# A change to a kernel

A Trainium2 kernel in Tile for eight cores. Each change is traced through the code before it is run; then its result is given, and at the end why.

## The inputs

From the reference program:

~~~python
kernel_name = 'mk_seq_postln_d1_jaxref_r8_6734e9'
~~~

The reference program's inputs, by name, type and shape, before any split over the cores:

~~~text
L0_attn_x: bfloat16 [8, 256, 128]
L0_attn_Wq: bfloat16 [128, 128]
L0_attn_bq: bfloat16 [128]
L0_attn_Wk: bfloat16 [128, 8]
L0_attn_bk: bfloat16 [8]
L0_attn_Wv: bfloat16 [128, 8]
L0_attn_bv: bfloat16 [8]
L0_attn_Wo: bfloat16 [128, 128]
L0_attn_bo: bfloat16 [128]
L0_ffn_g1: bfloat16 [128]
L0_ffn_g2: bfloat16 [128]
L0_ffn_wq: bfloat16 [128, 1024]
L0_ffn_wk: bfloat16 [128, 256]
L0_ffn_wv: bfloat16 [128, 256]
L0_ffn_wo: bfloat16 [1024, 128]
L0_ffn_router_w: bfloat16 [128, 8]
L0_ffn_router_b: bfloat16 [8]
L0_ffn_w1: bfloat16 [8, 128, 256]
L0_ffn_w2: bfloat16 [8, 128, 256]
L0_ffn_w3: bfloat16 [8, 256, 128]
~~~

## The kernel

This version passes the check below. Parts that the changes do not touch are left out, as marked.

~~~python
import numpy as np
import concourse.bass as bass
import concourse.tile as tile
from concourse import mybir
F32 = mybir.dt.float32
F32R = mybir.dt.float32r
BF = mybir.dt.bfloat16
U32 = mybir.dt.uint32
ALU = mybir.AluOpType
ACTF = mybir.ActivationFunctionType
AX = mybir.AxisListType
def input_shard_spec():
    return {"L0_attn_x": (("core_a", "core_b", "hbm"), None, None)}
def _tables():
    t = np.arange(256, dtype=np.float32)
    fr = (1.0 / 10000.0 ** (np.arange(0, 8, 2, dtype=np.float32) / np.float32(8))).astype(np.float32)
    ang = (t[:, None] * fr[None, :]).astype(np.float32)
    s1, c1 = np.sin(ang), np.cos(ang)
    C1 = np.concatenate([c1, -c1], 1).reshape(2, 128, 8).transpose(1, 0, 2).reshape(128, 16)
    S1 = np.concatenate([s1, s1], 1).reshape(2, 128, 8).transpose(1, 0, 2).reshape(128, 16)
    th = (10000.0 ** (-np.arange(0, 64, 2, dtype=np.float32) / 64)).astype(np.float32)
    tk = np.outer(t, th).astype(np.float32)
    c2, s2 = np.cos(tk).T, np.sin(tk).T
    C2 = np.concatenate([c2, c2, c2, c2], 0)
    S2 = np.concatenate([-s2, s2, -s2, s2], 0)
    iota = np.tile(np.arange(8, dtype=np.float32)[None], (128, 1))
    return np.ascontiguousarray(np.concatenate([C1, S1, iota], 1).astype(np.float32)), np.ascontiguousarray(
        np.concatenate([C2, S2], 1).astype(np.float32)
    )
def kernel(tc, ins, outs):
    nc = tc.nc
    out = outs[0]
    A = {k[8:]: v for k, v in ins.items() if k.startswith("L0_attn_")}
# ... lines 34 to 36 left out
    ropec_d = nc.inline_tensor(ropec, name="ropec")
    rmask_d = nc.inline_tensor(np.tril(np.ones((8, 8), np.float32), -1), name="rmask")
    from contextlib import ExitStack
    PE, ACT, DVE, POOL = mybir.EngineType.PE, mybir.EngineType.Activation, mybir.EngineType.DVE, mybir.EngineType.Pool
    NV = 192
    with ExitStack() as es:
        cp = es.enter_context(tc.sbuf_pool(name="const", bufs=1))
        wk_ = es.enter_context(tc.sbuf_pool(name="work", bufs=1))
        ppool = es.enter_context(tc.sbuf_pool(name="pp", bufs=4))
        psS = es.enter_context(tc.psum_pool(name="psS", bufs=2))
        psm = es.enter_context(tc.psum_pool(name="psm", bufs=1))
        tiles = {}
        def T(shape, dt, name):
            if name not in tiles:
                tiles[name] = wk_.tile(shape, dt, name=name)
            return tiles[name]
        def bank(i, shape, dt=F32, name="sm"):
            return psm.tile(shape, dt, tag="b%d" % i, name="%s_b%d" % (name, i))
        es.enter_context(tc.manual_schedule(engines={PE, ACT, DVE, POOL}))
        warmt = cp.tile([128, 512], BF, name="warmt")
        nc.vector.memset(warmt[:], 0.0)
        wps = bank(3, [128, 512], name="warm")
        def warm(n, cols=512):
            for _ in range(n):
                nc.tensor.matmul(wps[:, 0:cols], lhsT=warmt[:, 0:128], rhs=warmt[:, 0:cols], start=True, stop=True)
        ball = cp.tile([1, 144], BF, name="ball")
        nc.gpsimd.dma_start(out=ball[:, 0:128], in_=A["bq"][:].unsqueeze(0))
        nc.gpsimd.dma_start(out=ball[:, 128:136], in_=A["bk"][:].unsqueeze(0))
        nc.gpsimd.dma_start(out=ball[:, 136:144], in_=A["bv"][:].unsqueeze(0))
        x_sb = cp.tile([128, 2, 128], BF, name="x_sb")
        nc.sync.dma_start(out=x_sb[:], in_=A["x"].rearrange("o (q p) c -> p (o q) c", p=128))
        wall = cp.tile([128, 144], BF, name="wall")
        nc.scalar.dma_start(out=wall[:, 0:128], in_=A["Wq"][:, :])
        nc.sync.dma_start(out=wall[:, 128:136], in_=A["Wk"][:, :])
        nc.scalar.dma_start(out=wall[:, 136:144], in_=A["Wv"][:, :])
        idf = cp.tile([128, 128], F32, name="idf")
        idb = cp.tile([128, 128], BF, name="idb")
        onesb = cp.tile([128, 128], BF, name="onesb")
        nc.vector.memset(idf[:], 0.0)
        nc.gpsimd.affine_select(out=idb[:], in_=idf[:], pattern=[[-1, 128]], compare_op=ALU.not_equal, fill=1.0, base=0, channel_multiplier=1)
        nc.gpsimd.affine_select(out=idf[:], in_=idf[:], pattern=[[-1, 128]], compare_op=ALU.not_equal, fill=1.0, base=0, channel_multiplier=1)
        nc.vector.memset(onesb[:], 1.0)
        sc_sb = cp.tile([128, 40], F32, name="sc_sb")
        nc.sync.dma_start(out=sc_sb[:], in_=smallc_d[:, :])
        C1 = sc_sb[:, 0:16].rearrange("p (q d) -> p q d", q=2)
        S1 = sc_sb[:, 16:32].rearrange("p (q d) -> p q d", q=2)
        iota = sc_sb[:, 32:40]
        wo1 = cp.tile([128, 128], BF, name="wo1")
        nc.sync.dma_start(out=wo1[:], in_=A["Wo"][:, :])
        bob = cp.tile([128, 128], BF, name="bob")
        nc.sync.dma_start(out=bob[:], in_=A["bo"][:].partition_broadcast(128))
        g1 = cp.tile([128, 1], BF, name="g1")
        nc.sync.dma_start(out=g1[:], in_=Fi["g1"][:].unsqueeze(1))
        wk2 = cp.tile([128, 256], BF, name="wk2")
        nc.sync.dma_start(out=wk2[:], in_=Fi["wk"][:, :])
        wq2 = cp.tile([128, 1024], BF, name="wq2")
        nc.sync.dma_start(out=wq2[:], in_=Fi["wq"][:, :])
        tab2 = cp.tile([128, 2, 256], F32, name="tab2")
        nc.sync.dma_start(out=tab2[:], in_=ropec_d[:, :].rearrange("p (a t) -> p a t", a=2))
        wv2 = cp.tile([128, 256], BF, name="wv2")
        nc.sync.dma_start(out=wv2[:], in_=Fi["wv"][:, :])
        wo2 = cp.tile([128, 8, 128], BF, name="wo2")
        nc.sync.dma_start(out=wo2[:], in_=Fi["wo"].rearrange("(k p) d -> p k d", p=128))
        g2 = cp.tile([128, 1], BF, name="g2")
        nc.sync.dma_start(out=g2[:], in_=Fi["g2"][:].unsqueeze(1))
        g2b16 = cp.tile([128, 128], BF, name="g2b16")
        g2b = cp.tile([128, 128], F32, name="g2b")
        nc.sync.dma_start(out=g2b16[:], in_=Fi["g2"][:].partition_broadcast(128))
        rw_b = cp.tile([128, 8], BF, name="rw_b")
        nc.sync.dma_start(out=rw_b[:], in_=Fi["router_w"][:, :])
        rbb = cp.tile([128, 8], BF, name="rbb")
        nc.sync.dma_start(out=rbb[:], in_=Fi["router_b"][:].partition_broadcast(128))
        pid = nc.sync.partition_id()
        rmask = cp.tile([1, 8], F32, name="rmask_sb")
        nc.sync.dma_start(out=rmask[:], in_=rmask_d[bass.ds(pid, 1), :])
        rmb = cp.tile([1, 8, 128], BF, name="rmb")
        w1 = cp.tile([128, 8, 256], BF, name="w1")
        nc.sync.dma_start(out=w1[:], in_=Fi["w1"].rearrange("e d h -> d e h"))
        w2 = cp.tile([128, 8, 256], BF, name="w2")
        nc.sync.dma_start(out=w2[:], in_=Fi["w2"].rearrange("e d h -> d e h"))
        w3 = cp.tile([128, 8, 2, 128], BF, name="w3")
        nc.sync.dma_start(out=w3[:], in_=Fi["w3"].rearrange("e (c p) d -> p e c d", p=128))
        utri = cp.tile([128, 128], BF, name="utri")
        ustr = cp.tile([128, 128], BF, name="ustr")
        nc.gpsimd.affine_select(out=utri[:], in_=onesb[:], pattern=[[1, 128]], compare_op=ALU.is_ge, fill=0.0, base=0, channel_multiplier=-1)
        nc.gpsimd.affine_select(out=ustr[:], in_=onesb[:], pattern=[[1, 128]], compare_op=ALU.is_gt, fill=0.0, base=0, channel_multiplier=-1)
        vst = wk_.tile([128, 2, NV], F32R, name="vst")
        vf = wk_.tile([128, 2, 8], F32, name="vf")
        nc.vector.memset(vst[:, :, 18:NV].bitcast(F32), 0.0)
        nc.vector.memset(vst[:, :, 16:18].bitcast(F32), 1.0)
        warm(4)
        xT = wk_.tile([128, 2, 128], BF, name="xT")
        pt = bank(0, [128, 2, 128], BF)
        for q in range(2):
            nc.tensor.transpose(pt[:, q, :], x_sb[:, q, :], idb[:])
        nc.vector.tensor_copy(xT[:], pt[:])
        R = wk_.tile([128, 17, 2, 8], F32, name="R")
        Rb = wk_.tile([128, 17, 2, 8], F32, name="Rb")
        pq = bank(1, [128, 2, 144])
        for q in range(2):
            nc.tensor.matmul(pq[:, q, :], lhsT=xT[:, q, :], rhs=wall[:], start=True, stop=False)
            nc.tensor.matmul(pq[:, q, :], lhsT=onesb[0:1, :], rhs=ball[:], start=False, stop=True)
        warm(5)
        qk = pq[:, :, 0:136].rearrange("p q (h d) -> p h q d", d=8)
        nc.vector.tensor_tensor(out=R[:], in0=qk, in1=C1.unsqueeze(1).to_broadcast([128, 17, 2, 8]), op=ALU.mult)
        for a in range(2):
            nc.vector.tensor_tensor(out=Rb[:, :, :, 4 * a : 4 * a + 4], in0=qk[:, :, :, 4 - 4 * a : 8 - 4 * a], in1=S1[:, :, 0:4].unsqueeze(1).to_broadcast([128, 17, 2, 4]), op=ALU.mult)
        nc.scalar.copy(vf[:], pq[:, :, 136:144])
        nc.vector.tensor_add(R[:], R[:], Rb[:])
        Q32 = wk_.tile([128, 4, 2, 4, 4, 8], BF, name="Q32")
        K32 = wk_.tile([128, 2, 4, 4, 8], BF, name="K32")
        rk = R[:, 16, :, :].unsqueeze(2).to_broadcast([128, 2, 8, 8])
        kv = K32[:].rearrange("p q c (b a) d -> p q (c b) a d", a=2)
        QT = wk_.tile([128, 4, 2, 128], BF, name="QT")
        KT = wk_.tile([128, 2, 128], BF, name="KT")
        def q_parts(j):
            h = slice(4 * j, 4 * j + 4)
            r = R[:, h].rearrange("p h q d -> p q h d").unsqueeze(3).to_broadcast([128, 2, 4, 2, 8])
            return r, [Q32[:, j, :, :, c : c + 2, :] for c in (0, 2)]
        def q_hi(j, copy):
            r, (hi, lo) = q_parts(j)
            copy(hi, r)
        def q_lo(j):
            r, (hi, lo) = q_parts(j)
            nc.vector.tensor_tensor(out=lo, in0=r, in1=hi, op=ALU.subtract)
        def q_turn(j, copy):
            pqt = bank(2 - j % 2, [128, 2, 128], BF, name="pqt")
            for q in range(2):
                nc.tensor.transpose(pqt[:, q, :], Q32[:, j, q].rearrange("p h a d -> p (h a d)"), idb[:])
            copy(QT[:, j], pqt[:])
        q_hi(0, nc.scalar.copy)
        q_hi(1, nc.scalar.copy)
        nc.vector.tensor_copy(kv[:, :, :, 0, :], rk)
        nc.vector.tensor_tensor(out=kv[:, :, :, 1, :], in0=rk, in1=kv[:, :, :, 0, :], op=ALU.subtract)
        pk = bank(0, [128, 2, 128], BF)
        for q in range(2):
            nc.tensor.transpose(pk[:, q, :], K32[:, q].rearrange("p c a d -> p (c a d)"), idb[:])
        q_lo(0)
        q_lo(1)
        nc.scalar.copy(KT[:], pk[:])
        q_turn(0, nc.vector.tensor_copy)
        q_turn(1, nc.vector.tensor_copy)
        warm(1)
        for j in (2, 3):
            q_hi(j, nc.vector.tensor_copy)
        for j in (2, 3):
            q_lo(j)
        nc.vector.tensor_copy(vst[:, :, 0:8], vf[:])
        nc.vector.tensor_tensor(out=vst[:, :, 8:16], in0=vf[:], in1=vst[:, :, 0:8].bitcast(F32), op=ALU.subtract)
        wq2s = cp.tile([128, 1024], BF, name="wq2s")
        wk2s = cp.tile([128, 256], BF, name="wk2s")
        g1f = cp.tile([128, 1], F32, name="g1f")
        wo1f = cp.tile([128, 128], F32, name="wo1f")
        nc.gpsimd.tensor_copy(wo1f[:], wo1[:])
        g2f = cp.tile([128, 1], F32, name="g2f")
        xb = wk_.tile([128, 2, 128], F32, name="xb")
        onesf = cp.tile([1, 128], F32, name="onesf")
        mhalf = cp.tile([128, 2, 1], F32, name="mhalf")
        v2h = wk_.tile([128, 2, 4, 66], BF, name="v2h")
        nc.vector.memset(v2h[:, :, :, 64:66], 1.0)
        v2r = wk_.tile([128, 2, 4, 66], F32R, name="v2r")
        nc.vector.memset(v2r[:, :, :, 64:66].bitcast(F32), 1.0)
        nc.vector.memset(mhalf[:], -0.5)
        nc.vector.memset(onesf[:], 1.0)
        def swap_copy(eng, dst, src, h, d):
            dv = dst.rearrange("p (h a d) -> p h a d", a=2, d=d)
            sv = src.rearrange("p (h a d) -> p h a d", a=2, d=d)
            eng.tensor_copy(dv[:, :, 0, :], sv[:, :, 1, :])
            eng.tensor_copy(dv[:, :, 1, :], sv[:, :, 0, :])
        R128 = float(np.sqrt(128.0))
        h2 = wk_.tile([128, 2, 128], F32, name="h2")
        iota1 = wk_.tile([128, 8], F32, name="iota1")
        ebase = cp.tile([128, 2, 1], F32, name="ebase")
        nc.vector.memset(ebase[:], float(np.e))
        one2 = cp.tile([128, 2, 1], F32, name="one2")
        mone2 = cp.tile([128, 2, 1], F32, name="mone2")
        o1 = wk_.tile([128, 2, 16, 8], F32, name="o1")
        o1w = wk_.tile([128, 2, 16, 16], F32, name="o1w")
        po = []
        poB = []
        rec1 = wk_.tile([128, 2, 16, 1], F32, name="rec1")
        def score_chunk(ps, lhs, rhs):
            for kb, lo, hi in ((0, 0, 256), (1, 256, 384)):
                for i in range(2):
                    nc.tensor.matmul(ps[:, i, lo:hi], lhsT=lhs(i, kb), rhs=rhs(i, kb), start=True, stop=True)
        def exp_mask(ps, scale, dt=F32R):
            P = ppool.tile([128, 2, 384], dt, name="P", tag="P")
            nc.scalar.activation(P[:], ps[:, :, 0:384], ACTF.Exp, scale=scale)
            for b in (0, 256):
                pv = P[:, :, b : b + 128]
                nc.gpsimd.affine_select(out=pv, in_=pv if dt == F32 else pv.bitcast(F32), pattern=[[0, 2], [1, 128]], compare_op=ALU.is_ge, fill=0.0, base=0, channel_multiplier=-1)
            return P
        def hi_bits(P):
            return P[:].bitcast(BF).rearrange("p i (t two) -> p i t two", two=2)[:, :, :, 1]
        def p_low(P):
            Pl = ppool.tile([128, 2, 384], BF, name="Pl", tag="Pl")
            nc.vector.tensor_tensor(out=Pl[:], in0=P[:], in1=hi_bits(P), op=ALU.subtract)
            return Pl
        vb = wk_.tile([128, 2, 64], BF, name="vb")
        nc.vector.memset(vb[:, :, 18:64], 0.0)
        nc.vector.memset(vb[:, :, 16:18], 1.0)
        nc.vector.tensor_copy(vb[:, :, 0:8], vf[:])
        nc.vector.tensor_tensor(out=vb[:, :, 8:16], in0=vf[:], in1=vb[:, :, 0:8], op=ALU.subtract)
        def norm1(q, h, pvs):
            nc.vector.reciprocal(rec1[:, q, h], pvs[..., 16:17])
            nc.vector.tensor_tensor(out=o1w[:, q, h], in0=pvs[..., 0:16], in1=rec1[:, q, h].to_broadcast(list(pvs.shape[:-1]) + [16]), op=ALU.mult)
        def pv_1(c, P):
            if c == 0:
                po.extend([bank(2, [128, 512], name="po"), bank(0, [128, 512], name="po")])
            if c == 5:
                poB.append(psS.tile([128, 2, 512], F32, tag="S", name="poB"))
            for i in range(2):
                if c < 5:
                    h = 2 * c + i
                    o_ = slice(18 * h, 18 * h + 64)
                    for n, w in enumerate((hi_bits(P), Pls[c])):
                        nc.tensor.matmul(po[0][:, o_], lhsT=w[:, i, 0:128], rhs=vb[:, 0, :], start=(n == 0), stop=(n == 1))
                    for n, w in enumerate((hi_bits(P), Pls[c])):
                        nc.tensor.matmul(po[1][:, o_], lhsT=w[:, i, 128:256], rhs=vb[:, 0, :], start=(n == 0), stop=False)
                        nc.tensor.matmul(po[1][:, o_], lhsT=w[:, i, 256:384], rhs=vb[:, 1, :], start=False, stop=(n == 1))
                else:
                    h = 2 * (c - 5) + i
                    o_ = slice(18 * h, 18 * h + NV)
                    nc.tensor.matmul(poB[0][:, 0, o_], lhsT=P[:, i, 0:128], rhs=vst[:, 0, :], start=True, stop=True)
                    nc.tensor.matmul(poB[0][:, 1, o_], lhsT=P[:, i, 128:256], rhs=vst[:, 0, :], start=True, stop=False)
                    nc.tensor.matmul(poB[0][:, 1, o_], lhsT=P[:, i, 256:384], rhs=vst[:, 1, :], start=False, stop=True)
            if c == 4:
                for q in range(2):
                    norm1(q, slice(0, 10), po[q][:, 0:180].rearrange("p (h d) -> p h d", d=18))
                for q in range(2):
                    nc.vector.tensor_tensor(out=o1[:, q, 0:10], in0=o1w[:, q, 0:10, 0:8], in1=o1w[:, q, 0:10, 8:16], op=ALU.add)
        Ps = {}
        Pls = {}
        for s in range(8 + 4):
            if s >= 4:
                pv_1(s - 4, Ps.pop(s - 4))
            if s < 8:
                ps = psS.tile([128, 2, 512], F32, tag="S", name="S")
                def lhs(i, kb, s=s):
                    r = 32 * ((2 * s + i) % 4)
                    return KT[r : r + 32, kb, :]
                def rhs(i, kb, s=s):
                    h = 2 * s + i
                    r = 32 * (h % 4)
                    return QT[r : r + 32, h // 4, kb:2, :].rearrange("p q t -> p (q t)")
                score_chunk(ps, lhs, rhs)
                Ps[s] = exp_mask(ps, float(1.0 / np.sqrt(8.0)), F32 if s < 5 else F32R)
            if s in (1, 2):
                q_turn(1 + s, nc.vector.tensor_copy)
            if s < 5:
                Pls[s] = p_low(Ps[s])
            if s < 3:
                warm(2)
            if s == 9:
                nc.vector.tensor_copy(g1f[:], g1[:])
                nc.vector.tensor_tensor(out=xb[:], in0=x_sb[:], in1=bob[:].unsqueeze(1).to_broadcast([128, 2, 128]), op=ALU.add)
        norm1(slice(0, 2), slice(10, 16), poB[0][:, :, 0:108].rearrange("p q (h d) -> p q h d", d=18))
        nc.vector.tensor_tensor(out=o1[:, :, 10:16], in0=o1w[:, :, 10:16, 0:8], in1=o1w[:, :, 10:16, 8:16], op=ALU.add)
        warm(3)
        def late_constants():
            nc.gpsimd.tensor_scalar(out=g2f[:], in0=g2[:], scalar1=R128, scalar2=None, op0=ALU.mult)
            nc.gpsimd.tensor_scalar(out=g2b[:], in0=g2b16[:], scalar1=R128, scalar2=None, op0=ALU.mult)
            nc.gpsimd.tensor_scalar(out=iota1[:], in0=iota, scalar1=1.0, scalar2=None, op0=ALU.add)
            nc.gpsimd.memset(one2[:], 1.0)
            nc.gpsimd.memset(mone2[:], -1.0)
            nc.gpsimd.tensor_copy(rmb[:], rmask[:].unsqueeze(2).to_broadcast([1, 8, 128]))
        def rsqrt(dst, src):
            nc.gpsimd.tensor_tensor(out=dst, in0=src, in1=mhalf[:], op=ALU.pow)
        tab2s = wk_.tile([128, 2, 256], F32, name="tab2s")
        def mid1(fast):
# ... lines 307 to 311 left out
            for q in range(2):
                nc.tensor.transpose(pots[q][:], o1[:, q].rearrange("p h d -> p (h d)"), idf[:])
                (nc.vector.tensor_copy if q == 0 else nc.scalar.copy)(o1T[:, q], pots[q][:])
            pas = [bank(0, [128, 128]), bank(1, [128, 128])]
            for q in range(2):
                nc.tensor.matmul(pas[q][:], lhsT=o1T[:, q, :], rhs=wo1f[:], start=True, stop=True)
            if fast:
                swap_copy(nc.vector, wk2s[:], wk2[:], 4, 32)
                swap_copy(nc.vector, wq2s[:], wq2[:], 16, 32)
                warm(4)
            for q in range(2):
                nc.vector.tensor_tensor(out=h1[:, q], in0=pas[q][:], in1=xb[:, q], op=ALU.add)
# ... lines 324 to 346 left out
            for q in range(2):
                nc.tensor.transpose(msb[:, 128 * q : 128 * q + 128], ms1[:, q, :].to_broadcast([128, 128]), idf[:])
            nc.vector.tensor_tensor(out=tab2s[:], in0=tab2[:], in1=msb[:].unsqueeze(1).to_broadcast([128, 2, 256]), op=ALU.mult)
            return h1, mv1, rs1, x1, x1p, xnh, xnl, ms1
        h1, mv1, rs1, x1, x1p, xnh, xnl, ms1 = mid1(True)
        xh = xnh[:].rearrange("p q t -> p (q t)")
        xl = xnl[:].rearrange("p q t -> p (q t)")
        v2l = wk_.tile([128, 2, 4, 64], BF, name="v2l")
        pab = [None]
        def proj(wp, wsw, pr=None):
            if pr is None:
                pr = bank(0, [128, 2, 256], name="proj")[:]
            proj_half(pr, wp, wsw, 0)
            proj_half(pr, wp, wsw, 1)
            return pr
        def proj_half(pr, wp, wsw, n):
            for a, w in enumerate((wp, wsw)):
                nc.tensor.matmul(pr[:, a, :], lhsT=w, rhs=(xh, xl)[n], start=(n == 0 and a == 0), stop=(n == 1), skip_group_check=True)
        def rope2(pr, dst, eng=nc.vector):
            ab = ppool.tile([128, 2, 256], F32, name="ab", tag="ab")
            nc.vector.tensor_tensor(out=ab[:], in0=pr, in1=tab2s[:], op=ALU.mult)
            eng.tensor_tensor(out=dst, in0=ab[:, 0, :], in1=ab[:, 1, :], op=ALU.add)
        def wcols(w, c):
            return w[:, 128 * c : 128 * c + 128]
        k2T = wk_.tile([128, 2, 256], F32, name="k2T")
        q2T = wk_.tile([128, 8, 256], F32, name="q2T")
        o2 = wk_.tile([128, 2, 16, 64], F32, name="o2")
        rec2 = wk_.tile([128, 2, 16, 1], F32, name="rec2")
        oTh = wk_.tile([128, 8, 256], BF, name="oTh")
        oTl = wk_.tile([128, 8, 256], BF, name="oTl")
        nm1 = wk_.tile([128, 2, 1], F32, name="nm1")
        x1c = wk_.tile([128, 2, 129], F32, name="x1c")
        nc.gpsimd.memset(x1c[:, :, 128:129], float(np.sqrt(128.0 * 1e-6)))
        def x1_out():
            for q in range(2):
                nc.vector.scalar_tensor_tensor(out=nm1[:, q], in0=mv1[:, q, 0:1], scalar=-1.0, in1=rs1[:, q], op0=ALU.mult, op1=ALU.mult)
            for q in range(2):
                nc.scalar.activation(x1[:, q], h1[:, q], ACTF.Identity, scale=rs1[:, q, :], bias=nm1[:, q, :])
            for q in range(2):
                for b in range(2):
                    nc.sync.dma_start(out=x1p[64 * q : 64 * q + 64, b, :], in_=x1[b::2, q, :])
        k2h = wk_.tile([128, 2, 256], BF, name="k2h")
        k2l = wk_.tile([128, 2, 256], BF, name="k2l")
        q2h = wk_.tile([128, 8, 256], BF, name="q2h")
        q2l = wk_.tile([128, 8, 256], BF, name="q2l")
        fills = [psS.tile([128, 2, 2, 256], F32, tag="S", name="S") for _ in range(2)]
# ... lines 393 to 396 left out
        for w in w0:
            proj_half(*w, 1)
        rope2(pk0, k2T[:, 0, :], nc.gpsimd)
        pk1 = proj(wcols(wk2, 1), wcols(wk2s, 1), bank(3, [128, 2, 256], name="proj")[:])
        rope2(pq0, q2T[:, 0, :])
        pq1 = proj(wcols(wq2, 1), wcols(wq2s, 1))
        rope2(pk1, k2T[:, 1, :], nc.gpsimd)
        pv = bank(2, [128, 2, 256])
        for q in range(2):
# ... lines 406 to 409 left out
        for q in range(2):
            nc.scalar.mul(v2h[:, q, :, 0:64], pvv[:, q], ms1[:, q, :])
        nc.scalar.copy(v2r[:, :, :, 0:64], v2h[:, :, :, 0:64])
        def pv_2r(P, kvs, po2):
            Ph = hi_bits(P)
            for i in range(2):
                for q, blks in ((0, ((0, 0),)), (1, ((128, 0), (256, 1)))):
                    for n, (b, kb) in enumerate(blks):
                        nc.tensor.matmul(po2[:, q, i, :], lhsT=P[:, i, b : b + 128], rhs=v2r[:, kb, kvs[i], :], start=(n == 0), stop=False)
                    for n, (b, kb) in enumerate(blks):
                        nc.tensor.matmul(po2[:, q, i, 0:64], lhsT=Ph[:, i, b : b + 128], rhs=v2l[:, kb, kvs[i], :], start=False, stop=(n == len(blks) - 1))
            return po2
        def pv_2(P, Pl, kvs):
            Ph = hi_bits(P)
            po2 = bank(1, [128, 2, 2, 66])
            for i in range(2):
                kvh = kvs[i]
                for q, blks in ((0, ((0, 0),)), (1, ((128, 0), (256, 1)))):
                    for n, (b, kb) in enumerate(blks):
                        nc.tensor.matmul(po2[:, q, i, :], lhsT=Ph[:, i, b : b + 128], rhs=v2h[:, kb, kvh, :], start=(n == 0), stop=False)
                        nc.tensor.matmul(po2[:, q, i, 0:64], lhsT=Ph[:, i, b : b + 128], rhs=v2l[:, kb, kvh, :], start=False, stop=False)
                    for n, (b, kb) in enumerate(blks):
                        nc.tensor.matmul(po2[:, q, i, :], lhsT=Pl[:, i, b : b + 128], rhs=v2h[:, kb, kvh, :], start=False, stop=(n == len(blks) - 1))
            return po2
        def scores3(ps, c):
            t = c % 2
            for kb, lo, hi in ((0, 0, 256), (1, 256, 384)):
                for n, (k_, q_) in enumerate(((k2h, q2h), (k2l, q2h), (k2h, q2l))):
                    for i in range(2):
                        r = slice(64 * i, 64 * i + 64)
                        nc.tensor.matmul(ps[:, i, lo:hi], lhsT=k_[r, t, 128 * kb : 128 * kb + 128], rhs=q_[r, c, 128 * kb : 256], start=(n == 0), stop=(n == 2))
        pacc = bank(3, [128, 2, 129], name="pacc")
        onescol = cp.tile([128, 1], F32, name="onescol")
        nc.vector.memset(onescol[:], 1.0)
        sfc = wk_.tile([128, 2, 32], F32, name="sfc")
        sfn = wk_.tile([128, 2], F32, name="sfn")
        def safe_count(n, r):
            rv = r[:].rearrange("p q h o -> p (q h o)")
            nc.vector.tensor_scalar(out=sfc[:, n], in0=rv, scalar1=1e-30, scalar2=None, op0=ALU.is_gt)
            nc.vector.scalar_tensor_tensor(out=sfc[:, n], in0=rv, scalar=1e25, in1=sfc[:, n], op0=ALU.is_lt, op1=ALU.mult, accum_out=sfn[:, n : n + 1])
        Pls = {}
        pfs = {}
        gdum = wk_.tile([1, 1], BF, name="gdum")
        def low(d):
            if d in pfs:
                nc.vector.tensor_tensor(out=oTl[:, d], in0=pfs.pop(d), in1=oTh[:, d], op=ALU.subtract)
        def score2(c):
            ps = psS.tile([128, 2, 512], F32, tag="S", name="S")
            if c < 3:
                score_chunk(
                    ps,
                    lambda i, kb: k2T[64 * i : 64 * i + 64, c % 2, 128 * kb : 128 * kb + 128],
                    lambda i, kb: q2T[64 * i : 64 * i + 64, c, 128 * kb : 256],
                )
            else:
                scores3(ps, c)
            return ps
        def q_split(x):
            nc.scalar.copy(q2h[:, x], q2T[:, x])
            nc.gpsimd.tensor_tensor(out=q2l[:, x], in0=q2T[:, x], in1=q2h[:, x], op=ALU.subtract)
        def q_proj(x):
            rope2(proj(wcols(wq2, x), wcols(wq2s, x)), q2T[:, x, :], nc.gpsimd)
        split_before = {2: 3, 3: 4}
        split_after = {3: 5, 4: 6, 5: 7}
        projs = {0: 2, 1: 3, 2: 4, 3: 6, 4: 7}
        for c in range(0, 8 + 3):
            sc_now = {6: (6, 7), 7: ()}.get(c, (c,) if c < 6 else ())
            pss = [score2(x) for x in sc_now]
            if c in split_before:
                q_split(split_before[c])
            if c == 3:
                Pls[2] = p_low(Ps[2])
                rope2(pr5, q2T[:, 5, :], nc.gpsimd)
            for x, ps in zip(sc_now, pss):
                Ps[x] = exp_mask(ps, 0.125, F32R if x == 6 else F32)
            if c in split_after:
                q_split(split_after[c])
# ... lines 487 to 490 left out
            if c == 7:
                nc.gpsimd.tensor_copy(x1c[:, :, 0:128], x1p[:])
            if c == 8:
                late_constants()
# ... lines 495 to 504 left out
            if c == 0:
                for q in range(2):
                    nc.vector.scalar_tensor_tensor(out=v2l[:, q], in0=pvv[:, q], scalar=ms1[:, q, :], in1=v2h[:, q, :, 0:64], op0=ALU.mult, op1=ALU.subtract)
            if c == 1:
                Pls[c] = p_low(Ps[c])
            d = c - 1
            if 0 <= d < 8:
                P = Ps.pop(d)
                kvs = [(2 * d + i) % 4 for i in range(2)]
                po2 = pv_2(P, Pls.pop(d), kvs) if d != 6 else pv_2r(P, kvs, psS.tile([128, 2, 2, 66], F32, tag="S", name="po6"))
                rec = rec2[:, :, 2 * d : 2 * d + 2, :]
                nc.vector.reciprocal(rec, po2[:, :, :, 64:65])
                nc.vector.tensor_tensor(out=o2[:, :, 2 * d : 2 * d + 2, :], in0=po2[:, :, :, 0:64], in1=rec.to_broadcast([128, 2, 2, 64]), op=ALU.mult)
                if d == 7:
                    safe_count(1, rec2)
# ... lines 520 to 524 left out
            if 0 <= d < 8:
                pt2 = bank(0 if d in (5, 7) else 2, [128, 2, 128])
                for q in range(2):
                    nc.tensor.transpose(pt2[:, q, :], o2[:, q, 2 * d : 2 * d + 2, :].rearrange("p h d -> p (h d)"), idf[:])
# ... lines 529 to 532 left out
                else:
                    tail = psS.tile([128, 2, 512], F32, tag="S", name="tail")
# ... lines 535 to 537 left out
                    flag = wk_.tile([1, 1], mybir.dt.int32, name="flag")
# ... lines 539 to 542 left out
                if d == 6:
                    nc.scalar.activation(gdum[:], onesf[0:1, 0:1], ACTF.Gelu)
            if c == 8:
                fillt = psS.tile([128, 2, 512], F32, tag="S", name="fillt")
# ... lines 547 to 551 left out
            for d in {8: (), 9: (5, 6)}.get(c, (c - 3,)):
                if d < 0:
                    continue
                for j in range(2):
                    for n, src in enumerate((oTh, oTl)):
                        w = src[:, d].rearrange("p (t two) -> p two t", two=2)[:, j, :]
                        nc.tensor.matmul(pacc[:, j, 0:128], lhsT=w, rhs=wo2[:, d, :], start=(d == 0 and j == 0 and n == 0), stop=(d == 7 and n == 1), skip_group_check=True)
            if c == 2:
                pr5 = proj(wcols(wq2, 5), wcols(wq2s, 5))
        warm2 = []
        def warmb(n):
            for _ in range(n):
                nc.tensor.matmul(warm2[-1][:], lhsT=warmt[:, 0:128], rhs=warmt[:], start=True, stop=True)
        def true_max(lhs, rhs, scale, dt=F32R):
            ps = psS.tile([128, 2, 512], F32, tag="S", name="S")
# ... lines 567 to 569 left out
            X = T([128, 2, 384], F32, name="Xs")
            nc.scalar.copy(X[:], ps[:, :, 0:384])
            for b in (0, 256):
                xv = X[:, :, b : b + 128]
                nc.gpsimd.affine_select(out=xv, in_=xv, pattern=[[0, 2], [-1, 128]], compare_op=ALU.is_ge, fill=-3e38, base=0, channel_multiplier=1)
            nm = T([128, 2, 2], F32, name="nm")
            rng = (slice(0, 128), slice(128, 384))
            for qb in range(2):
                nc.vector.reduce_max(nm[:, :, qb : qb + 1], X[:, :, rng[qb]], axis=AX.X)
# ... lines 579 to 582 left out
            pt_ = psS.tile([128, 2, 512], F32, tag="S", name="S")
# ... lines 584 to 586 left out
            P = ppool.tile([128, 2, 384], dt, name="P", tag="P")
            nc.vector.tensor_copy(P[:], pt_[:, :, 0:384])
            return P
        def slow_attention():
            po_s = T([128, 2, 2, 18], F32, name="po_s")
            QTj = T([128, 2, 128], BF, name="QTj")
            with tc.For_i(0, 4, 1) as j:
                nc.vector.tensor_copy(QTj[:], QT[:, bass.ds(j, 1)].rearrange("p o q t -> p (o q) t"))
                for u in range(2):
                    P = true_max(
                        lambda i, n: KT[32 * (2 * u + i) : 32 * (2 * u + i) + 32, 0:n, :].rearrange("p q t -> p (q t)"),
                        lambda i, qb: QTj[32 * (2 * u + i) : 32 * (2 * u + i) + 32, qb, :],
                        float(1.0 / np.sqrt(8.0)),
                    )
                    pp_ = bank(2 * u, [128, 2, 2, 18], name="pp_")
# ... lines 602 to 609 left out
                    for i in range(2):
                        nc.vector.tensor_tensor(out=o1[:, :, bass.ds(j * 4 + (2 * u + i), 1), :].rearrange("p q o d -> p q (o d)"), in0=po_s[:, :, i, 0:8], in1=rc[:, :, i, :].to_broadcast([128, 2, 8]), op=ALU.mult)
            mid1(False)
            for u in range(2):
# ... lines 614 to 623 left out
            x1_out()
            nc.gpsimd.tensor_copy(x1c[:, :, 0:128], x1p[:])
            hacc = T([128, 2, 128], F32, name="hacc")
            nc.vector.memset(hacc[:], 0.0)
# ... lines 628 to 637 left out
            with tc.For_i(0, 8, 1) as c:
# ... lines 639 to 641 left out
                P = true_max(
# ... lines 643 to 653 left out
                nc.vector.reciprocal(rc[:], po2[:, :, :, 64:65])
                nc.vector.tensor_tensor(out=oc[:], in0=po2[:, :, :, 0:64], in1=rc[:].to_broadcast([128, 2, 2, 64]), op=ALU.mult)
                pt2 = bank(2, [128, 2, 128], name="pt2_s")
                for q in range(2):
# ... lines 658 to 662 left out
                for jj in range(2):
                    for n, src in enumerate((och, ocl)):
                        w = src[:].rearrange("p (t two) -> p two t", two=2)[:, jj, :]
                        nc.tensor.matmul(pa[:, jj, :], lhsT=w, rhs=wo2[:, bass.ds(c, 1), :].rearrange("p o d -> p (o d)"), start=(n == 0), stop=(n == 1))
                nc.vector.tensor_tensor(out=hacc[:], in0=hacc[:], in1=pa[:], op=ALU.add)
            nc.vector.tensor_tensor(out=pacc[:, :, 0:128], in0=hacc[:], in1=x1c[:, :, 0:128], op=ALU.add)
            nc.scalar.activation(gdum[:], onesf[0:1, 0:1], ACTF.Gelu)
        with tc.If(nc.values_load(flag[0:1, 0:1], min_val=0, max_val=1) == 1):
            slow_attention()
        sq = wk_.tile([128, 2, 129], F32, name="sq")
        ms2 = wk_.tile([128, 2, 1], F32, name="ms2")
# ... lines 674 to 676 left out
        warm2.append(bank(1, [128, 512], name="warm2"))
# ... lines 678 to 683 left out
        hTh = wk_.tile([128, 2, 128], BF, name="hTh")
        hTl = wk_.tile([128, 2, 128], BF, name="hTl")
        rsqrt(ms2[:], ms2[:])
        xfc = wk_.tile([128, 2, 128], BF, name="xfc")
# ... lines 688 to 691 left out
        lg = wk_.tile([128, 2, 8], F32, name="lg")
        xf = wk_.tile([128, 2, 128], F32, name="xf")
        acc = wk_.tile([128, 2, 128], F32, name="acc")
        d01 = wk_.tile([128, 2, 1], F32, name="d01")
        e01 = wk_.tile([128, 2, 1], F32, name="e01")
        PT = nc.gpsimd.tensor_tensor
        PT(out=xf[:], in0=hv, in1=g2b[:].unsqueeze(1).to_broadcast([128, 2, 128]), op=ALU.mult)
        xw = wk_.tile([128, 2, 128], BF, name="xw")
        PT(out=xw[:], in0=xf[:], in1=ms2[:].to_broadcast([128, 2, 128]), op=ALU.mult)
        PT(out=acc[:], in0=x1c[:, :, 0:128], in1=hv, op=ALU.add)
        pxf = bank(3, [128, 2, 128], BF, name="pxf")
# ... lines 703 to 709 left out
        xfb = wk_.tile([128, 256], BF, name="xfb")
# ... lines 711 to 713 left out
        top = wk_.tile([128, 2, 8], F32, name="top")
        idx = wk_.tile([128, 2, 8], U32, name="idx")
# ... lines 716 to 719 left out
        PT(out=d01[:], in0=top[:, :, 1:2], in1=top[:, :, 0:1], op=ALU.subtract)
        PT(out=e01[:], in0=ebase[:], in1=d01[:], op=ALU.pow)
        idxf = wk_.tile([128, 2, 2], F32, name="idxf")
        nc.vector.tensor_copy(idxf[:], idx[:, :, 0:2])
        oh = wk_.tile([128, 2, 2, 8], BF, name="oh")
        iob = iota.unsqueeze(1).unsqueeze(1).to_broadcast([128, 2, 2, 8])
        nc.vector.tensor_tensor(out=oh[:], in0=idxf[:].unsqueeze(3).to_broadcast([128, 2, 2, 8]), in1=iob, op=ALU.is_equal)
        hb = wk_.tile([128, 8, 2, 256], BF, name="hb")
        ysb = wk_.tile([128, 8, 2, 128], BF, name="ysb")
        ubs = {}
        def uw(e):
            if e == 0:
                pu = [warm2[-1][:], bank(3, [128, 512], name="U")[:]]
            elif e % 3 == 0:
                pu = [bank(1, [128, 512], name="U")[:], bank(3, [128, 512], name="U")[:]]
            else:
                t = psS.tile([128, 2, 512], F32, tag="S", name="U")
                pu = [t[:, 0, :], t[:, 1, :]]
            for n, w in enumerate((w1, w2)):
                for c in range(2):
                    nc.tensor.matmul(pu[n][:, 256 * c : 256 * c + 256], lhsT=w[:, e, 128 * c : 128 * c + 128], rhs=xfb[:], start=True, stop=True)
            return pu
        def um(e, pu):
            ub = ppool.tile([128, 512], F32, name="ub", tag="ub")
            nc.scalar.copy(ub[:], pu[0])
            nc.vector.tensor_tensor(out=ub[:], in0=ub[:], in1=pu[1], op=ALU.mult)
            ubs[e] = ub
        def gel(e):
            nc.scalar.activation(hb[:, e], ubs.pop(e)[:].rearrange("p (c t) -> p c t", c=2), ACTF.Gelu)
        yps = {}
        def ym(e):
# ... lines 751 to 754 left out
            elif e in (2, 6):
                yp = psS.tile([128, 2, 128], F32, tag="S", name="yp")[:]
            elif e < 6:
                yp = bank({3: 1, 4: 3, 5: 2}[e], [128, 2, 128], name="yp")[:]
            else:
                yp = [bank(1, [128, 128], name="yp")[:], psS.tile([128, 128], F32, tag="S", name="yp")[:]]
            for q in range(2):
                for c in range(2):
                    nc.tensor.matmul(yp[q] if e == 7 else yp[:, q, :], lhsT=hb[:, e, c, 128 * q : 128 * q + 128], rhs=w3[:, e, c, :], start=(c == 0), stop=(c == 1))
            yps[e, 0] = yp
            return yp
        ohc = wk_.tile([128, 2, 2, 8], BF, name="ohc")
# ... lines 767 to 775 left out
        cnt = wk_.tile([1, 16], BF, name="cnt")
# ... lines 777 to 785 left out
        every = wk_.tile([1, 8, 16], BF, name="every")
# ... lines 787 to 789 left out
        NE = 5
        sc = wk_.tile([128, 2, 2], F32, name="sc")
        ohe = wk_.tile([128, 2, 2, 8], F32, name="ohe")
        em = wk_.tile([128, 2, 2, 8], F32, name="em")
        ak = wk_.tile([128, 2, 2], F32, name="ak")
        tm = wk_.tile([128, 2, 2], F32, name="tm")
        mm = wk_.tile([128, 2, 1], F32, name="mm")
        wy = wk_.tile([128, 2, 1], F32, name="wy")
        wx = wk_.tile([128, 2, 1], F32, name="wx")
        dgx = wk_.tile([128, 2, 128], BF, name="dgx")
        nwx = wk_.tile([128, 2, 1], F32, name="nwx")
        coef = wk_.tile([128, 2, 8], F32, name="coef")
        dg = wk_.tile([128, 2, NE, 128], BF, name="dg")
        idb8 = idb[:].unsqueeze(1).to_broadcast([128, NE, 128])
        f4 = "p q k e -> p (q k e)"
        PT(out=ohe[:], in0=oh[:], in1=iob, op=ALU.mult)
# ... lines 806 to 811 left out
        def route(n):
            if n == 0:
                for r in range(8):
                    nc.tensor.matmul(pos[:].rearrange("p q f -> p (q f)"), lhsT=rmb[:, r, :], rhs=every[:, r, :].unsqueeze(1).to_broadcast([1, 2, 16]), start=False, stop=(r == 7), **({} if r == 7 else skip))
                nc.vector.scalar_tensor_tensor(out=em[:].rearrange(f4), in0=pos[:].rearrange("p q f -> p (q f)"), scalar=256.0, in1=ohe[:].rearrange(f4), op0=ALU.is_lt, op1=ALU.mult)
            if n == 1:
                nc.vector.reduce_max(ak[:], em[:], axis=AX.X)
            if n == 2:
                nc.gpsimd.tensor_scalar(out=tm[:], in0=ak[:], scalar1=0.0, scalar2=None, op0=ALU.is_gt)
                nc.vector.tensor_tensor(out=mm[:], in0=ak[:, :, 0:1], in1=ak[:, :, 1:2], op=ALU.max)
                PT(out=tm[:], in0=tm[:], in1=sc[:], op=ALU.mult)
# ... lines 823 to 825 left out
            if n == 4:
                for q in range(2):
                    nc.gpsimd.tensor_scalar(out=coef[:, q, :], in0=iota1[:], scalar1=mm[:, q, :], scalar2=wy[:, q, :], op0=ALU.is_equal, op1=ALU.mult)
                for q in range(2):
                    PT(out=dg[:, q], in0=idb8, in1=coef[:, q, 0:NE].unsqueeze(2).to_broadcast([128, NE, 128]), op=ALU.mult)
                PT(out=dgx[:], in0=idb[:].unsqueeze(1).to_broadcast([128, 2, 128]), in1=nwx[:].to_broadcast([128, 2, 128]), op=ALU.mult)
        um(1, u1)
        um(2, us.pop(2))
# ... lines 834 to 836 left out
        def combine(q, xs):
            for x in xs:
                if x < NE:
                    nc.tensor.matmul(yc[:, q, :], lhsT=dg[:, q, x, :], rhs=ysb[:, x, q, :], start=False, stop=False, skip_group_check=True)
                elif x == 8:
                    nc.tensor.matmul(yc[:, q, :], lhsT=dgx[:, q], rhs=xw[:, q, :], start=False, stop=False, skip_group_check=True)
                else:
                    nc.tensor.matmul(yc[:, q, :], lhsT=idb[:], rhs=ysb[:, x, q, :], start=False, stop=(x == 7), skip_group_check=True)
        for e in range(1, 9):
# ... lines 846 to 895 left out
        fin = wk_.tile([128, 2, 128], BF, name="fin")
        st3 = wk_.tile([128, 2, 6], F32, name="st3")
        mv3 = wk_.tile([128, 2, 2], F32, name="mv3")
        rs3 = wk_.tile([128, 2, 1], F32, name="rs3")
        def layer_norm():
            for q in range(2):
                nc.vector.bn_stats(st3[:, q, :], yc[:, q, :])
            for q in range(2):
                nc.vector.bn_aggr(mv3[:, q, :], st3[:, q, :])
            cen = wk_.tile([128, 2, 128], F32, name="cen")
            nc.vector.tensor_scalar(out=rs3[:], in0=mv3[:, :, 1:2], scalar1=1e-5, scalar2=None, op0=ALU.add)
            rsqrt(rs3[:], rs3[:])
            for q in range(2):
                nc.vector.tensor_scalar(out=cen[:, q], in0=yc[:, q, :], scalar1=mv3[:, q, 0:1], scalar2=None, op0=ALU.subtract)
            nc.scalar.mul(fin[:, 0], cen[:, 0], rs3[:, 0, :])
            nc.vector.tensor_scalar(out=fin[:, 1], in0=cen[:, 1], scalar1=rs3[:, 1, :], scalar2=None, op0=ALU.mult)
        full = wk_.tile([128, 8, 256], BF, name="full")
        finv = fin[:].rearrange("p q d -> p (q d)")
        NP = 4
        W = 128 // NP
        rows = [slice(W * n, W * n + W) for n in range(NP)]
        parts = [full[r] for r in rows]
        outv = out.rearrange("r (p two) d -> p r (two d)", two=2)
# ... lines 919 to 927 left out
~~~

## The check

Each version is built for the chip and then run in the instruction-level simulator with its race detector on. The run must end, and the outputs must be finite and agree with the reference within bounds. A version can fail by a data race, a semaphore race, a deadlock, NaN or inf, wrong values, a read of memory that it has not written, or a refusal by the build. The simulator fills memory that was never written with NaN and refuses most reads of bytes that still belong to an earlier tile. Tile gives a tile its slot at its first write; tiles of one tag take their slots in the order in which the code first writes them, while other ready work may be reordered; a deadlock over slots is found when the kernel is built.

## Change 1, to the kernel above

~~~diff
--- before.py
+++ after.py
@@ -60,14 +60,14 @@
             for _ in range(n):
                 nc.tensor.matmul(wps[:, 0:cols], lhsT=warmt[:, 0:128], rhs=warmt[:, 0:cols], start=True, stop=True)
         ball = cp.tile([1, 144], BF, name="ball")
-        nc.gpsimd.dma_start(out=ball[:, 0:128], in_=A["bq"][:].unsqueeze(0))
-        nc.gpsimd.dma_start(out=ball[:, 128:136], in_=A["bk"][:].unsqueeze(0))
+        nc.gpsimd.dma_start(out=ball[:, 8:136], in_=A["bq"][:].unsqueeze(0))
+        nc.gpsimd.dma_start(out=ball[:, 0:8], in_=A["bk"][:].unsqueeze(0))
         nc.gpsimd.dma_start(out=ball[:, 136:144], in_=A["bv"][:].unsqueeze(0))
         x_sb = cp.tile([128, 2, 128], BF, name="x_sb")
         nc.sync.dma_start(out=x_sb[:], in_=A["x"].rearrange("o (q p) c -> p (o q) c", p=128))
         wall = cp.tile([128, 144], BF, name="wall")
-        nc.scalar.dma_start(out=wall[:, 0:128], in_=A["Wq"][:, :])
-        nc.sync.dma_start(out=wall[:, 128:136], in_=A["Wk"][:, :])
+        nc.scalar.dma_start(out=wall[:, 8:136], in_=A["Wq"][:, :])
+        nc.sync.dma_start(out=wall[:, 0:8], in_=A["Wk"][:, :])
         nc.scalar.dma_start(out=wall[:, 136:144], in_=A["Wv"][:, :])
         idf = cp.tile([128, 128], F32, name="idf")
         idb = cp.tile([128, 128], BF, name="idb")
@@ -124,6 +124,19 @@
         vf = wk_.tile([128, 2, 8], F32, name="vf")
         nc.vector.memset(vst[:, :, 18:NV].bitcast(F32), 0.0)
         nc.vector.memset(vst[:, :, 16:18].bitcast(F32), 1.0)
+        onesf = cp.tile([1, 128], F32, name="onesf")
+        mhalf = cp.tile([128, 2, 1], F32, name="mhalf")
+        v2h = wk_.tile([128, 2, 4, 66], BF, name="v2h")
+        nc.vector.memset(v2h[:, :, :, 64:66], 1.0)
+        v2r = wk_.tile([128, 2, 4, 66], F32R, name="v2r")
+        nc.vector.memset(v2r[:, :, :, 64:66].bitcast(F32), 1.0)
+        nc.vector.memset(mhalf[:], -0.5)
+        nc.vector.memset(onesf[:], 1.0)
+        ebase = cp.tile([128, 2, 1], F32, name="ebase")
+        nc.vector.memset(ebase[:], float(np.e))
+        vb = wk_.tile([128, 2, 64], BF, name="vb")
+        nc.vector.memset(vb[:, :, 18:64], 0.0)
+        nc.vector.memset(vb[:, :, 16:18], 1.0)
         warm(4)
         xT = wk_.tile([128, 2, 128], BF, name="xT")
         pt = bank(0, [128, 2, 128], BF)
@@ -136,21 +149,24 @@
         for q in range(2):
             nc.tensor.matmul(pq[:, q, :], lhsT=xT[:, q, :], rhs=wall[:], start=True, stop=False)
             nc.tensor.matmul(pq[:, q, :], lhsT=onesb[0:1, :], rhs=ball[:], start=False, stop=True)
-        warm(5)
+        warm(4)
         qk = pq[:, :, 0:136].rearrange("p q (h d) -> p h q d", d=8)
-        nc.vector.tensor_tensor(out=R[:], in0=qk, in1=C1.unsqueeze(1).to_broadcast([128, 17, 2, 8]), op=ALU.mult)
-        for a in range(2):
-            nc.vector.tensor_tensor(out=Rb[:, :, :, 4 * a : 4 * a + 4], in0=qk[:, :, :, 4 - 4 * a : 8 - 4 * a], in1=S1[:, :, 0:4].unsqueeze(1).to_broadcast([128, 17, 2, 4]), op=ALU.mult)
+        def rotate(n0, n1):
+            r, rb, src, n = R[:, n0:n1], Rb[:, n0:n1], qk[:, n0:n1], n1 - n0
+            nc.vector.tensor_tensor(out=r, in0=src, in1=C1.unsqueeze(1).to_broadcast([128, n, 2, 8]), op=ALU.mult)
+            for a in range(2):
+                nc.vector.tensor_tensor(out=rb[:, :, :, 4 * a : 4 * a + 4], in0=src[:, :, :, 4 - 4 * a : 8 - 4 * a], in1=S1[:, :, 0:4].unsqueeze(1).to_broadcast([128, n, 2, 4]), op=ALU.mult)
+            nc.vector.tensor_add(r, r, rb)
+        rotate(0, 9)
         nc.scalar.copy(vf[:], pq[:, :, 136:144])
-        nc.vector.tensor_add(R[:], R[:], Rb[:])
         Q32 = wk_.tile([128, 4, 2, 4, 4, 8], BF, name="Q32")
         K32 = wk_.tile([128, 2, 4, 4, 8], BF, name="K32")
-        rk = R[:, 16, :, :].unsqueeze(2).to_broadcast([128, 2, 8, 8])
+        rk = R[:, 0, :, :].unsqueeze(2).to_broadcast([128, 2, 8, 8])
         kv = K32[:].rearrange("p q c (b a) d -> p q (c b) a d", a=2)
         QT = wk_.tile([128, 4, 2, 128], BF, name="QT")
         KT = wk_.tile([128, 2, 128], BF, name="KT")
         def q_parts(j):
-            h = slice(4 * j, 4 * j + 4)
+            h = slice(4 * j + 1, 4 * j + 5)
             r = R[:, h].rearrange("p h q d -> p q h d").unsqueeze(3).to_broadcast([128, 2, 4, 2, 8])
             return r, [Q32[:, j, :, :, c : c + 2, :] for c in (0, 2)]
         def q_hi(j, copy):
@@ -160,7 +176,7 @@
             r, (hi, lo) = q_parts(j)
             nc.vector.tensor_tensor(out=lo, in0=r, in1=hi, op=ALU.subtract)
         def q_turn(j, copy):
-            pqt = bank(2 - j % 2, [128, 2, 128], BF, name="pqt")
+            pqt = psS.tile([128, 2, 128], BF, tag="S", name="pqt") if j == 1 else bank(2 - j % 2, [128, 2, 128], BF, name="pqt")
             for q in range(2):
                 nc.tensor.transpose(pqt[:, q, :], Q32[:, j, q].rearrange("p h a d -> p (h a d)"), idb[:])
             copy(QT[:, j], pqt[:])
@@ -177,6 +193,7 @@
         q_turn(0, nc.vector.tensor_copy)
         q_turn(1, nc.vector.tensor_copy)
         warm(1)
+        rotate(9, 17)
         for j in (2, 3):
             q_hi(j, nc.vector.tensor_copy)
         for j in (2, 3):
@@ -190,14 +207,6 @@
         nc.gpsimd.tensor_copy(wo1f[:], wo1[:])
         g2f = cp.tile([128, 1], F32, name="g2f")
         xb = wk_.tile([128, 2, 128], F32, name="xb")
-        onesf = cp.tile([1, 128], F32, name="onesf")
-        mhalf = cp.tile([128, 2, 1], F32, name="mhalf")
-        v2h = wk_.tile([128, 2, 4, 66], BF, name="v2h")
-        nc.vector.memset(v2h[:, :, :, 64:66], 1.0)
-        v2r = wk_.tile([128, 2, 4, 66], F32R, name="v2r")
-        nc.vector.memset(v2r[:, :, :, 64:66].bitcast(F32), 1.0)
-        nc.vector.memset(mhalf[:], -0.5)
-        nc.vector.memset(onesf[:], 1.0)
         def swap_copy(eng, dst, src, h, d):
             dv = dst.rearrange("p (h a d) -> p h a d", a=2, d=d)
             sv = src.rearrange("p (h a d) -> p h a d", a=2, d=d)
@@ -206,8 +215,6 @@
         R128 = float(np.sqrt(128.0))
         h2 = wk_.tile([128, 2, 128], F32, name="h2")
         iota1 = wk_.tile([128, 8], F32, name="iota1")
-        ebase = cp.tile([128, 2, 1], F32, name="ebase")
-        nc.vector.memset(ebase[:], float(np.e))
         one2 = cp.tile([128, 2, 1], F32, name="one2")
         mone2 = cp.tile([128, 2, 1], F32, name="mone2")
         o1 = wk_.tile([128, 2, 16, 8], F32, name="o1")
@@ -232,9 +239,6 @@
             Pl = ppool.tile([128, 2, 384], BF, name="Pl", tag="Pl")
             nc.vector.tensor_tensor(out=Pl[:], in0=P[:], in1=hi_bits(P), op=ALU.subtract)
             return Pl
-        vb = wk_.tile([128, 2, 64], BF, name="vb")
-        nc.vector.memset(vb[:, :, 18:64], 0.0)
-        nc.vector.memset(vb[:, :, 16:18], 1.0)
         nc.vector.tensor_copy(vb[:, :, 0:8], vf[:])
         nc.vector.tensor_tensor(out=vb[:, :, 8:16], in0=vf[:], in1=vb[:, :, 0:8], op=ALU.subtract)
         def norm1(q, h, pvs):
~~~

### Trace

1. Hunks in order.
 - `ball`/`wall`: bk and Wk move to columns 0:8, bq and Wq to 8:136; bv and Wv stay at 136:144.
 - Memsets and tiles `onesf`, `mhalf`, `v2h`, `v2r`, `ebase`, `vb` move up before `warm(4)`.
 - `warm(5)` becomes `warm(4)` (bank tag b3).
 - `rotate(n0, n1)` replaces the one-shot rotation. It is called as (0, 9) at once and as (9, 17) after `q_turn(1)`, and it reads `pq` in tag b1.
 - `rk` uses `R[:, 0]`; `q_parts` uses `4j+1 : 4j+5`.
 - `q_turn(1)` takes a tile of psS tag "S" instead of b1.
 - The old places of the moved tiles are deleted.

2. Column layout. Do the DMA slices cover 0:144 exactly? They cover 8:136 (128 wide), 0:8 (8 wide) and 136:144. The sources have 128, 8 and 8 columns, so shapes match and nothing overlaps. `ball` and `wall` use the same layout, so the bias row matches the weight columns in `pq`. Row q of `pq` is then K | Q heads 0..15 | V. `vf` reads `pq[:, :, 136:144]`, still V.

3. Head indices. `qk` takes 0:136 and splits it as (h d) with d=8, giving 17 groups: group 0 is K, group 1+h is query head h. `rk = R[:, 0, :, :]` is therefore K. `q_parts`: j=0 gives 1:5 (heads 0..3), j=1 gives 5:9 (heads 4..7), j=2 gives 9:13, j=3 gives 13:17. The last end, 17, equals the extent of `R`. Downstream, `QT[r : r + 32, h // 4, ...]` still sees head h in block h//4. Consistent.

4. Does every read of `R` follow its rotation? `rotate(0, 9)` writes groups 0..8, which serve `rk`, `q_hi(0)`, `q_hi(1)`, `q_lo(0)` and `q_lo(1)`, reaching at most group 8. `rotate(9, 17)` writes 9..16 before the loop `for j in (2, 3): q_hi(j, ...)`. The two calls meet at 9 without gap. Inside each call, both `a` trips write `rb` columns 0:4 and 4:8 before the add reads them. No group is read unwritten.

5. Operands of `rotate`. `src` is `qk[:, n0:n1]`, shape [128, n, 2, 8]; `C1.unsqueeze(1).to_broadcast([128, n, 2, 8])` agrees for n=9 and n=8. `S1[:, :, 0:4]` broadcasts to [128, n, 2, 4], matching `rb[:, :, :, 4a:4a+4]` and the swapped halves of `src`. There is one PSUM input and one SBUF input, on VectorE, with fp32 outputs in SBUF. The Trainium skill's PSUM page permits at most one PSUM tensor input to a VectorE instruction; here exactly one is used. The add has two SBUF inputs, both starting at partition 0, so the different-quadrant hazard does not arise. The table is the same for each head, so K being group 0 changes no factor.

6. Lifetime of `pq`, now longer. Could b1 be taken before `rotate(9, 17)` reads it? The old `q_turn(1)` used `bank(2 - 1 % 2)` = bank 1; now it goes to psS, so between `pq` and the late rotation nothing requests b1: `q_turn(0)` uses b2, `pk` uses b0, `warm` uses b3. The next printed b1 request is `q_turn(3)` at s=2, whose transposes read `Q32[:, 3]`, itself made from the late rotation. So the release of `pq` precedes that write by data flow as well as by slot.

7. Cycle through b1? `q_turn(3)` on TensorE waits for VectorE's `q_hi(3)`/`q_lo(3)`, issued after `rotate(9, 17)`. Those wait for `pq` (matmuls long issued), for the `vf` copy on ACT and for earlier VectorE work. VectorE's earlier `q_turn(0)`/`q_turn(1)` copies wait for TensorE transposes that stand before the loop. Every wait points backwards in program order, so no cycle forms.

8. The new S tile. Is the slot large enough, given that the first S tile is now [128, 2, 128] BF, 512 bytes, while the later ones are [128, 2, 512] F32, 4096 bytes? Tiles of one tag share slots sized to the maximum of the tag, so a slot is 2 banks; 2×2 plus b0..b3 is 8 banks, unchanged.

9. S slot order. First writes: `pqt`(j=1) slot A, S0 slot B, S1 slot A, S2 slot B, and so on to S7, then `poB` at s=9. S1 waits for the copy into `QT[:, 1]`, which VectorE issues before `rotate(9, 17)` and which waits for nothing in the loop. S2 at s=2 waits for the activation of s=0. `poB` comes after S7 with both predecessors consumed by their exponentials. The shift by one slot leaves no consumer naming a fixed physical slot in the printed lines. No deadlock.

10. Stale bytes in slot A. S1 writes columns 0:384 of both i with `start=True`, and `exp_mask` reads `ps[:, :, 0:384]`. Columns outside are not read, so neither old `pqt` bytes nor NaN leak. The transposes fill all of `pqt[:, q, :]` for q=0,1 before the copy; unit step and even length keep bf16 pairs aligned.

11. Bank collisions. ACT reads `pq` for `vf` in the same bank as VectorE's rotations. A simultaneous read by two engines of one bank and quadrant collides according to the Trainium skill's PSUM page. Tile serializes same-bank pairs of two engines within a tensor, so `rotate(0, 9)`, the `vf` copy and `rotate(9, 17)` run in that order. While the late rotation reads b1, TensorE targets psS or b3. Closed.

12. `R` across engines. ACT reads groups 1..8 in `q_hi(0)`, `q_hi(1)`; the late rotation writes 9..16. The bytes are disjoint, and even a coarse dependency is acyclic, since ACT's copies wait only for `rotate(0, 9)`.

13. Moved memsets. `vb`: memset of 18:64 and 16:18 now precedes; `tensor_copy(vb[:, :, 0:8], vf[:])` and the subtract into 8:16 stay after `vf`. Column coverage is 0:64. `mhalf`, `onesf`, `ebase`, `v2h`, `v2r` are defined earlier than every printed use, each declared once after the deletions; values unchanged. All are VectorE writes to SBUF waiting on nothing, so they only delay the `xT` copy. The pools hold the same tiles.

14. `warm(4)`: `wps` is never read in the printed lines; the count affects timing only.

15. Left-out lines in `mid1`, `slow_attention` and `route` could name `R` or `pq`, but the printed uses reach attention only through `QT`, `KT`, `vf` and `o1`.

16. Weighing. No fault was reached. The riskiest new access is the late read of `pq` by `rotate(9, 17)`; it is closed by `psS.tile(...) if j == 1`, which keeps b1 free until `q_turn(3)`. Next is the smaller first S tile, closed by slots being sized to the tag's maximum. The expectation is that the outputs match and the build accepts the version.

Verdict before the run: it passes the check (chance of passing: 94 in 100).

### Result

The version passed the check.

## Why change 1 passed

A near version deadlocked:

~~~text
concourse.bass_interp.DeadlockException: Deadlock detected!
Tile pqt_b1_225 (needed by I-226, InstMatmult from kernel.py::168) is waiting for a slot of tag 'b1' of pool 'psm' (bufs=1); all of that tag's slots are held by sm_b1_192.
If the tiles on a line above must be live at the same time, raise bufs= for their tag or give some of them another tag.
Core 0, ins I-227, InstMatmult from kernel.py::168 deadlocked waiting for instruction I-226, InstMatmult from kernel.py::168 to start in instruction I-227
Core 0, ins I-228, InstTensorCopy from kernel.py::169 deadlocked waiting for instruction I-226, InstMatmult from kernel.py::168 to complete in instruction I-228
[cut]
~~~

From that version to this one (the hunks that bear on the fault; 5 others are left out):

~~~diff
--- before.py
+++ after.py
@@ -164,5 +177,5 @@
             nc.vector.tensor_tensor(out=lo, in0=r, in1=hi, op=ALU.subtract)
         def q_turn(j, copy):
-            pqt = bank(2 - j % 2, [128, 2, 128], BF, name="pqt")
+            pqt = psS.tile([128, 2, 128], BF, tag="S", name="pqt") if j == 1 else bank(2 - j % 2, [128, 2, 128], BF, name="pqt")
             for q in range(2):
                 nc.tensor.transpose(pqt[:, q, :], Q32[:, j, q].rearrange("p h a d -> p (h a d)"), idb[:])
~~~

The easiest place to break was the longer life of `pq`, the b1 tile. `rotate(9, 17)` still reads `pq` through `qk`, and it is traced after `q_turn(1, nc.vector.tensor_copy)`. The psm pool has `bufs=1`, so tag b1 has one slot, and a tile holds it until its last reader is done.

The near version shows the break. There `q_turn(1)` took `bank(2 - j % 2, ...)`, which is b1 for j=1. The message says `pqt_b1_225` waits for a slot of b1 held by `sm_b1_192`, which is `pq`: `bank(1, [128, 2, 144])` is the only b1 request with the default name `sm` that stands before `q_turn(1)`. The copy I-228 waits for the transpose I-226, I-226 waits for the slot, and the slot waits for the late rotation. Both that copy and the rotation are VectorE work in a manually scheduled order, the copy first, so the wait closes on itself.

The line `psS.tile([128, 2, 128], BF, tag="S", name="pqt") if j == 1` removes that b1 request. The next printed b1 request is `q_turn(3)` at s=2, whose data come from the late rotation, so `pq` is free by then. In the S tag the new tile comes first, and its copy stands before the late rotation, so its slot is released without waiting for the loop.

On a chip. No chip run of this version is shown, and a pass in the simulator leaves that open.

The trace in hindsight. Steps 6 and 7 decided it: they name b1 and the psS line as what keeps `pq` readable. Step 9 also holds: `pqt`, then S0 to S7, then `poB`, over two slots. The pass settles the doubts on the S order, the moved memsets and the column reorder, on this simulator only. Step 15 mentions left-out lines, but the verdict did not rest on them.

To carry over. When a late reader lengthens the life of a tile in a one-slot tag, list each request for that tag traced between its first write and its new last read, and check that none of them must finish before that read.
